# A change to a kernel

A Trainium2 kernel in raw Bass. Each change is traced through the code before it is run; then its result is given, and at the end why.

## The inputs

The reference program's inputs, by name, type and shape:

~~~text
x: float32 [6250, 32]
src: int32 [200000]
dst: int32 [200000]
edge_attr_3: float32 [200000, 3]
edge_weight1: float32 [200000, 1]
L0_gnn_stn1_w: float32 [125, 1, 64]
L0_gnn_stn1_b: float32 [64]
L0_gnn_stn2_w: float32 [125, 64, 64]
L0_gnn_stn2_b: float32 [64]
L0_gnn_stn3_w: float32 [64, 64]
L0_gnn_stn3_b: float32 [64]
L0_gnn_stn4_w: float32 [64, 3]
L0_gnn_stn4_b: float32 [3]
L0_gnn_conv_w: float32 [125, 32, 32]
L0_gnn_conv_b: float32 [32]
L1_gnn_W1: float32 [96, 32]
L1_gnn_b1: float32 [32]
L1_gnn_W2: float32 [32, 32]
L1_gnn_b2: float32 [32]
L1_gnn_W3: float32 [32, 32]
L1_gnn_b3: float32 [32]
L1_gnn_W4: float32 [32, 32]
L1_gnn_b4: float32 [32]
~~~

## The kernel

This version passes the check below. Parts that the changes do not touch are left out, as marked.

~~~python
from contextlib import ExitStack
import numpy as np
import concourse.bass as bass
from concourse import mybir
F32 = mybir.dt.float32
F16 = mybir.dt.float16
BF16 = mybir.dt.bfloat16
I32 = mybir.dt.int32
U32 = mybir.dt.uint32
ALU = mybir.AluOpType
ACT = mybir.ActivationFunctionType
AX = mybir.AxisListType.X
PE, DVE, ACTE, POOL = (mybir.EngineType.PE, mybir.EngineType.DVE, mybir.EngineType.Activation,
                       mybir.EngineType.Pool)
ds = bass.ds
P = 128
N, F, H = 6250, 32, 64
E = 200000
ET = -(-E // (P * 32)) * 32
# ... lines 20 to 22 left out
NA, ND = -(-N // SRC_SB), -(-N // DST_SB)
NBUCK = NA * ND
NBLK = -(-ND * DST_SB // (4 * P)) * 4
FULL_BLK, REST = N // P, N % P
KS, K3 = 5, 125
CH = 16
def chunks_for(buckets):
    tiles = (E + (P - 1) * buckets) // P
# ... lines 31 to 36 left out
GSLOT = 16
GT = P // GSLOT
HI = N // 64 + 1
PAD_NODE = HI * 64 - 1
NCK = -(-(-(-(E + GSLOT * N) // GSLOT)) // (2 * P)) * 2
NTS = NCK * CH
# ... lines 43 to 47 left out
NPAIRS = NCK // 2
BLANK_E = RANKS + GSLOT - E
# ... lines 50 to 56 stand in the diff
FAR = 6.5e7
ROWS, COLS = HI + NA, 64 + ND1
assert ROWS <= P
EPS = 1e-5
assert PAD_NODE >> SRC_SHIFT == NA - 1
# ... lines 62 to 73 left out
    def add(self, ins):
        ins.then_inc(self.sem, 1)
        self.n += 1
# ... lines 77 to 80 left out
    def do(self, ins):
        self.add(ins)
        self.wait()
# ... lines 84 to 104 left out
def split_parts(dve, st, parts, val, rest):
    st.do(dve.tensor_copy(parts[0], val))
    st.do(dve.tensor_tensor(rest, val, parts[0], ALU.subtract))
    st.do(dve.tensor_copy(parts[1], rest))
    st.do(dve.tensor_tensor(rest, rest, parts[1], ALU.subtract))
    st.do(dve.tensor_copy(parts[2], rest))
def program(nc, x, src, dst, attr, wt, stn1_w, stn1_b, stn2_w, stn2_b, stn3_w, stn3_b, stn4_w,
            stn4_b, conv_w, conv_b, W1, b1, W2, b2, W3, b3, W4, b4, out):
    root = ExitStack()
    with root:
        g = Program(nc=nc)
        def sb(name, shape, dt=F32, ctx=root):
            return ctx.enter_context(nc.sbuf_tensor(name, shape, dt))
# ... lines 118 to 127 left out
        g.sb, g.sem = sb, sem
# ... lines 129 to 137 left out
        g.local_rows = nc.dram_tensor("local_rows", (2, NQ * P, P), F16).ap()
        g.edge_rows = nc.dram_tensor("edge_rows", (P * ET, EDGE_W), F32).ap()
        g.edge_idx = nc.dram_tensor("edge_idx", (P * ET,), U32).ap()
        g.bucket_ends = nc.dram_tensor("bucket_ends", (NBUCK,), F32).ap()
        g.tab_b = nc.dram_tensor("tab_b", (NQ * P, 2), I32).ap()
        g.tab_k = nc.dram_tensor("tab_by_kind", (2, NQ * P), I32).ap()
        g.hi_rows = nc.dram_tensor("hi_rows", (2, ET, P), F16).ap()
        g.degrees = nc.dram_tensor("degrees", (NBLK * P, 1), F32).ap()
# ... lines 146 to 152 stand in the diff
        g.iotaf = sb("iotaf", [P, DST_SB])
        g.nodecol_i = sb("nodecol_i", [P, NCOL], I32)
        g.nodecol = sb("nodecol", [P, NCOL])
        g.ident = sb("ident", [P, P])
        g.before = sb("before", [P, P], F16)
# ... lines 158 to 163 left out
        g.node_in = sb("node_in_chunk", [P, NCK])
        g.group_n = sb("group_n", [P, NCK], U32)
        g.base = sb("base_block", [1, NCK], I32)
        g.edge_run, g.near_run = sb("edge_run_of_group", [P, 2, NPAIRS], U32), sb("near_run_of_group", [P, 2, NPAIRS], U32)
        g.left = sb("group_left", [P, 2, NPAIRS])
        with ExitStack() as c:
            g.x, g.h = sb("x_nodes_in", [P, NBLK, F], F32, c), sb("h_nodes_in", [P, NBLK, F], F32, c)
# ... lines 171 to 178 stand in the diff
            g.acc = sb("acc_h2", [P, NBLK, H], F32, c1)
            with ExitStack() as c2:
# ... lines 181 to 192 left out
            g.edges = sb("edges", [P, NT, EDGE_W], F32, c)
# ... lines 194 to 198 left out
def sort_edges(g, c, x, src, dst, attr, wt):
    nc, sem = g.nc, g.sem
    sb = lambda n, s, d=F32: g.sb(n, s, d, c)
# ... lines 202 to 212 left out
    HALF = STEP // 2
# ... lines 214 to 216 left out
        for hot, first, n, of in ((hot_row, 0, HI, hi16), (hot_row, HI, NA, sa16), (hot_col, 0, 64, lo),
                                  (hot_col, 64, ND1, sd16)):
# ... lines 219 to 223 left out
        for q, (bank, at) in enumerate(cells):
# ... lines 225 to 229 left out
    src_i, dst_i, tmp_i = (sbl(n, [P, ET], I32) for n in ("src_i", "dst_i", "tmp_i"))
# ... lines 231 to 234 left out
    rows16 = sbl("rows16_hi", [P, 4, P], F16)
    s_src, s_dst, s_attr, s_wt = sem("s_src_loaded"), sem("s_dst_loaded"), sem("s_attr_loaded"), sem("s_wt_loaded")
# ... lines 237 to 242 left out
    with nc.Block() as block:
        @block.sync
        def _(sp):
# ... lines 246 to 252 left out
            for buf, rows, done in ((attr_in[:, :, :], attr, s_attr), (wt_in[:, :].unsqueeze(2), wt, s_wt)):
                sp.dma_start(buf[0:FULL_E],
                             rows[0:FULL_E * ET, :].rearrange("(p t) k -> p t k", p=FULL_E)).then_inc(done, 16)
                if REST_E:
                    sp.dma_start(buf[FULL_E:FULL_E + 1, 0:REST_E],
                                 rows[FULL_E * ET:E, :].unsqueeze(0)).then_inc(done, 16)
# ... lines 259 to 268 left out
            sp.dma_start(g.group_info.rearrange("(p t) w -> p (t w)", p=P),
                         g.zero512[:, 0:NCK * INFO_W]).then_inc(s_fill, 16)
# ... lines 271 to 276 left out
        def _(pool):
# ... lines 278 to 288 left out
            pool.wait_ge(s_dst, PARTS * 16)
            pool.tensor_copy(row_of[:, :, 3], dst_i[:, :]).then_inc(s_rows, 1)
        @block.scalar
        def _(act):
            act.wait_ge(s_wt, PARTS * 16)
            act.activation(edge[:, :, 2], wt_in[:, :], ACT.Copy).then_inc(s_copied, 1)
# ... lines 295 to 360 left out
    first = sbt("first_group", [HI, 64])
# ... lines 362 to 366 left out
    tiles, tiles_i = sbt("bucket_tiles", [NA, ND]), sbt("bucket_tiles_i", [NA, ND], I32)
# ... lines 368 to 529 left out
    rows = sb("hi_rows_in", [P, 2, 2, STEP * P], F16)
# ... lines 531 to 533 left out
    chosen, chosen_b = sb("chosen", [P, 64, STEP]), sb("chosen_b", [P, ND1, STEP])
# ... lines 535 to 539 left out
    s_row, s_row_free = [sem(f"s_hi_rows{h}") for h in range(2)], sem("s_hi_rows_free")
    s_turned = sem("s_hots_turned")
    s_hots, s_table, s_cnt, s_gat = (sem(n) for n in ("s_hots_s", "s_start_table", "s_counted", "s_places"))
    s_chosen, s_idx, s_idx_b = sem("s_chosen"), sem("s_slot_idx"), sem("s_bucket_idx")
# ... lines 544 to 679 left out
    sb = lambda n, s, d=F32: g.sb(n, s, d, c)
# ... lines 681 to 685 left out
    highest, earlier = sb("highest", [1, INFO_W, NB * P]), sb("earlier", [1, INFO_W, COL])
# ... lines 687 to 813 left out
        self.knots, self.pos, self.ramp = knots, pos, ramp
# ... lines 815 to 843 left out
        sb = lambda n, s, d=F32: g.sb(f"{tag}_{n}", s, d, c)
        self.rows, self.idx = sb("send_rows", [P, DEEP, STEP, EDGE_W]), sb("send_idx", [P, DEEP, STEP], U32)
# ... lines 846 to 854 left out
def first_conv(g, c, stn1_w, stn1_b):
    nc, sem = g.nc, g.sem
    sb = lambda n, s, d=F32: g.sb(n, s, d, c)
    XY, STRIPS, PER = KS * KS, 4, CH // 4
    total, slot_dst = sb("sums1", [P, NBLK, H]), sb("slot_dst_in", [P, NTS])
# ... lines 860 to 872 left out
    low = sbl("member_low", [P, 32])
# ... lines 874 to 876 left out
    s_run, s_taken = sem("s_edge_runs"), sem("s_edge_runs_taken")
    s_real, s_turned, s_turn = sem("s_real_runs"), sem("s_runs_turned"), sem("s_pool_turns_runs")
# ... lines 879 to 882 left out
    s_out, s_hot, s_node, s_added = (sem(n) for n in ("s_group_sums_out", "s_node_hot", "s_node_sums", "s_nodes_added"))
# ... lines 884 to 886 left out
        for half in range(2):
# ... lines 888 to 891 left out
        for left in (1, 0):
            for half in range(2):
                chunk(LOOP - 1 - left, half, 2, left)
    with ExitStack() as c_ps:
# ... lines 896 to 898 left out
        with nc.Block() as block:
# ... lines 900 to 934 left out
            def _(dve):
# ... lines 936 to 951 left out
                def take(m):
# ... lines 953 to 963 left out
                    dve.tensor_copy(slot_dst[:, at], slot_rows[:, 3, :]).then_inc(s_taken, 1)
# ... lines 965 to 983 left out
                def node_hot(k, half):
                    dve.wait_ge(s_node, k + 1)
                    dve.tensor_scalar(hot[:, half, :], g.iotaf[:, 0:2 * P], g.node_in[:, ds(k, 1)], None,
                                      ALU.is_equal).then_inc(s_hot, 1)
                def add(k, half):
                    dve.wait_ge(s_node, k + 3)
                    dve.wait_ge(s_added, k + 1)
                    add_nodes(dve, g, pn[:, half, 0:2 * H], total, k, H).then_inc(s_added, 1)
# ... lines 992 to 1008 left out
            def _(act):
                def make_hats(k, half, pair):
                    act.wait_ge(s_basis, k + 1)
                    act.wait_ge(s_taken, pair + 2)
# ... lines 1013 to 1026 left out
                def keep_planes(k, half):
                    act.wait_ge(s_prod, k + 3)
                    act.wait_ge(s_weighed, k + 1)
                    act.activation(planes[:, half, :, :].rearrange("p g z -> p (g z)"), pa[:, half, 0:PER * GT * KS],
                                   ACT.Copy).then_inc(s_planes, 1)
                def chunk(i, half, made, left):
# ... lines 1033 to 1039 left out
                    act.activation(sums[:, half, :], ph[:, half, 0:H], ACT.Copy).then_inc(s_out, 1)
# ... lines 1041 to 1046 left out
            def _(pe):
                pe.sem_inc(s_node, 2)
                pe.sem_inc(s_added, 1)
# ... lines 1050 to 1065 left out
                def weigh(k, half):
                    pe.wait_ge(s_planes, k + 3)
                    pe.wait_ge(s_out, k + 1)
                    pe.sem_inc(s_pe_turn, 1)
                    for z in range(KS):
                        for strip in range(STRIPS):
                            at = slice(32 * strip, 32 * strip + 32)
                            last = pe.matmul(ph[at, half, 0:H], planes[at, half, :, z], weights[at, z, :],
                                             start=(z == 0), stop=(z == KS - 1))
                    last.then_inc(s_weighed, 1)
                def node_sums(k, half, after):
                    pe.wait_ge(s_out, k + 3)
                    pe.wait_ge(s_hot, k + 1)
                    if after:
                        pe.wait_ge(s_added, k)
# ... lines 1081 to 1084 left out
                def chunk(i, half, made, left):
                    k = i * 2 + half
                    if left >= 1 or half == 0:
                        products(k + 1, 1 - half)
                    weigh(k, half)
                    if made >= 1:
                        node_sums(k - 1, 1 - half, made >= 2)
                products(0, 0)
                all_chunks(pe, chunk)
# ... lines 1094 to 1101 stand in the diff
    s_dve2, s_min, s_exp, s_h1, s_put = sem("s_dve_e"), sem("s_min1"), sem("s_exp1"), sem("s_h1"), sem("s_h1_put")
    with ExitStack() as c_ps:
        pd = c_ps.enter_context(nc.psum_tensor("pd1", [P, 2, 512], F32))
        with nc.Block() as block:
            @block.tensor
            def _(pe):
                pe.wait_ge(s_low, 1)
                for m in range(NTR):
# ... lines 1110 to 1116 stand in the diff
                act.activation(e1[:, :, :], e1[:, :, :], ACT.Exp).then_inc(s_exp, 1)
                for m in range(NTR):
                    n = min(P, NTS - m * P)
# ... lines 1120 to 1126 stand in the diff
                zz = z[:, :, :]
                st.do(dve.tensor_tensor(zz, zz, g.rdeg[:, :].unsqueeze(2).to_broadcast([P, NBLK, H]), ALU.mult))
                st.do(dve.tensor_tensor(zz, zz, b1v[:, :].unsqueeze(1).to_broadcast([P, NBLK, H]), ALU.add))
# ... lines 1130 to 1139 stand in the diff
                dve.sem_inc(s_h1, 1)
            @block.sync
            def _(sp):
                rows = g.h1_rows.rearrange("(b p) f -> p b f", p=P)
                sp.wait_ge(s_h1, 1)
                sp.dma_start(rows[:, :, 0:H], z[:, :, :]).then_inc(s_put, 16)
# ... lines 1146 to 1152 stand in the diff
def second_conv(g, c, w_dram):
    nc, sem = g.nc, g.sem
    sb = lambda n, s, d=F32: g.sb(f"c2_{n}", s, d, c)
    sm = lambda n: sem(f"s_c2_{n}")
    width = H
    KP = P // width
    HALF = CH // 2
    ROUNDS, TR = 4, CH // 4
# ... lines 1161 to 1181 left out
    s_run, s_taken, s_away = sm("near_runs_sent"), sm("near_runs_taken"), sm("near_h_out")
    s_idx, s_tick, s_pe_turn = [sm(f"idx{b}") for b in range(2)], sm("turns"), sm("pe_turns")
    s_basis, s_outer, s_kept, s_used = sm("basis"), sm("outer"), sm("outer_kept"), sm("outer_used")
    s_turned, s_fold, s_y = sm("out_turned"), sm("out_folded"), sm("y")
    s_hot, s_node, s_added = sm("node_hot"), sm("node_sums"), sm("nodes_added")
    pa = c.enter_context(nc.psum_tensor("c2_pa", [P, 4, 512], F32))
    py = c.enter_context(nc.psum_tensor("c2_py", [P, 512], F32))
# ... lines 1189 to 1194 left out
        for half in range(2):
# ... lines 1196 to 1199 left out
        for half in range(2):
# ... lines 1201 to 1204 left out
    with nc.Block() as block:
        @block.sync
        def _(sp):
# ... lines 1208 to 1214 left out
            def keep_h(m):
                sp.wait_ge(s_taken, m + 2)
                sp.dma_start(near_rows[:, ds(m * (2 * CH), 2 * CH), :], near_h[:, :, :]).then_inc(s_away, 16)
            def bring_edges(i, r):
                step = i * DEEP + r
                sp.wait_ge(sending.s_sent[r], i * (STEP * 16) + 16)
                sp.dma_start(sending.rows[:, r, :, :], edge_rows[:, ds(step * STEP, STEP), :]).then_inc(sending.s_in[r], 16)
# ... lines 1222 to 1247 left out
        def _(pool):
# ... lines 1249 to 1259 left out
            def fetch_runs(m, stored):
                for b in range(2):
                    pool.wait_ge(s_stored[b], stored * 16)
                pool.wait_ge(s_taken, m + 1)
# ... lines 1264 to 1300 left out
        def _(dve):
# ... lines 1302 to 1325 left out
            def make_basis(k, half, part):
                st = Steps(dve, s_dve, k * S + BASE + (S - PART if part else 0))
                at = g.edges[:, ds(k * CH + part * HALF, HALF), :]
                tiles = slice(half * CH + part * HALF, half * CH + (part + 1) * HALF)
# ... lines 1330 to 1343 left out
            def add(k):
                dve.wait_ge(s_node, k + 1)
                dve.wait_ge(s_added, k + 1)
                add_nodes(dve, g, pn[:, 0:2 * width], total, k, width).then_inc(s_added, 1)
            def chunk(i, half, first, last):
# ... lines 1349 to 1355 left out
                dve.tensor_scalar(hot[:, :], g.iotaf[:, 0:2 * P], g.node_in[:, ds(k, 1)], None,
                                  ALU.is_equal).then_inc(s_hot, 1)
# ... lines 1358 to 1366 left out
        def _(act):
            def keep(k, half, rnd):
                act.wait_ge(s_outer, k * ROUNDS + (rnd + 1 + 2 * ROUNDS))
# ... lines 1370 to 1374 left out
            def keep_out(k):
                act.wait_ge(s_fold, k + 1)
                act.activation(y[:, :], pf[:, 0:width], ACT.Copy).then_inc(s_y, 1)
            def chunk(i, half, first, last):
# ... lines 1379 to 1388 left out
                act.activation(group_order, strip_order, ACT.Copy).then_inc(s_turned, 1)
# ... lines 1390 to 1394 left out
        def _(pe):
            pe.sem_inc(s_added, 1)
# ... lines 1397 to 1400 left out
            def outer_products(k, half, rnd, loads):
                if rnd % 2 == 0:
                    pe.wait_ge(s_basis, k * 2 + (rnd // 2 + 5))
                pe.wait_ge(s_kept, k * ROUNDS + (rnd + 1))
# ... lines 1405 to 1413 left out
            def weigh(k, half, rnd):
                if rnd == 0:
                    pe.wait_ge(s_kept, k * ROUNDS + (ROUNDS + 1))
                    pe.sem_inc(s_pe_turn, 1)
                for f in range(rnd * width // ROUNDS, (rnd + 1) * width // ROUNDS):
                    n = f % KP
                    last = pe.matmul(py[n * width:(n + 1) * width, 0:P], weights[:, f, :], outer[:, half, f, :],
                                     start=(f < KP), stop=(f >= width - KP))
                if rnd == ROUNDS - 1:
                    last.then_inc(s_used, 1)
            def fold_out(k):
                pe.wait_ge(s_turned, k + 1)
                pe.matmul(pf[:, 0:width], turned[:, :], fold[:, :], start=True, stop=True).then_inc(s_fold, 1)
            def node_sums(k):
                pe.wait_ge(s_y, k + 1)
                pe.wait_ge(s_hot, k + 1)
                pe.wait_ge(s_added, k + 1)
# ... lines 1431 to 1450 left out
def shift_network(g, c, stn2_b, stn3_w, stn3_b, stn4_w, stn4_b):
    nc, sem = g.nc, g.sem
    sb = lambda n, s, d=F32: g.sb(n, s, d, c)
# ... lines 1454 to 1476 left out
    NG = NBLK // 4
# ... lines 1478 to 1484 stand in the diff
    with ExitStack() as c1:
        pt = c1.enter_context(nc.psum_tensor("pt2", [P, 2, 512], F32))
        pd = c1.enter_context(nc.psum_tensor("pd2", [P, 2, 512], F32))
        pf = c1.enter_context(nc.psum_tensor("pf2", [P, 512], F32))
        with nc.Block() as block:
# ... lines 1490 to 1522 left out
            def _(act):
                act.wait_ge(s_w, 64)
                for n in range(NG):
                    act.wait_ge(s_tr, n + 1)
                    act.activation(hT[:, n * 512:(n + 1) * 512], pt[0:H, n % 2, :], ACT.Copy).then_inc(s_hT, 1)
# ... lines 1528 to 1537 left out
            def _(dve):
# ... lines 1539 to 1546 left out
                dve.sem_inc(s_elu, 1)
                dve.wait_ge(s_t, 1)
# ... lines 1549 to 1556 stand in the diff
    sm = lambda n: sem(f"s_c3_{n}")
    KP = P // F
    HALF = CH // 2
    ROUNDS, TR = 4, CH // 4
    LOOP = NCK // 2
# ... lines 1562 to 1564 left out
    pos, away = sb("pos", [P, 2, CH, 3]), sb("knot_distance", [P, 2, CH * 3, KS - 2])
# ... lines 1566 to 1570 left out
    near, bits = sb("near", [P, 2, CH, F]), sb("lane_bits", [P, 3], I32)
# ... lines 1572 to 1574 left out
    turned, y = sb("group_out_turned", [P, P]), sb("group_out", [P, F])
    hot = sb("node_hot", [P, 2 * P])
# ... lines 1577 to 1586 stand in the diff
    s_own_idx = sm("own_idx")
    s_tick, s_pe_turn = sm("turns"), sm("pe_turns")
    s_basis, s_outer, s_kept, s_used = sm("basis"), sm("outer"), sm("outer_kept"), sm("outer_used")
# ... lines 1590 to 1602 stand in the diff
    TAIL = 4
    def all_chunks(eng, chunk):
        for half in range(2):
            chunk(0, half, half == 0, NCK)
        with eng.Fori(0, LOOP - 1 - TAIL // 2) as i:
            for half in range(2):
                chunk(i + 1, half, False, NCK)
# ... lines 1610 to 1614 left out
    with nc.Block() as block:
        @block.sync
        def _(sp):
            sp.wait_ge(s_set, 1)
            sp.dma_start(weights[:, :, :], w_dram).then_inc(s_w, 16)
# ... lines 1620 to 1627 stand in the diff
                    if not last or n < DEEP - 2:
                        sp.wait_ge(s_dst, k + 1)
                        dst_rows(k + 2, n % 2)
# ... lines 1631 to 1634 left out
                    sp.dma_start(sending.rows[:, n, :, :], edge_rows[:, ds(step * STEP, STEP), :]).then_inc(sending.s_in[n], 16)
# ... lines 1636 to 1643 left out
        def _(pool):
# ... lines 1645 to 1647 left out
            with pool.Fori(0, NCK // DEEP) as i:
# ... lines 1649 to 1652 left out
                for n in range(DEEP):
# ... lines 1654 to 1662 left out
                    for q in range(STEP):
                        pool.indirect_dma_start(g.edges_b, bass.IndirectOffsetOnAxis(sending.idx[:, n, q:q + 1], 0),
                                                sending.rows[:, n, q, :], None, bounds_check=last_place,
                                                oob_is_err=False).then_inc(sending.s_sent[n], 16)
            for n in range(DEEP):
                pool.wait_ge(sending.s_sent[n], NCK // DEEP * (STEP * 16) + 16)
        @block.vector
        def _(dve):
# ... lines 1671 to 1677 stand in the diff
            st.do(dve.tensor_tensor(fold[:, :], g.ident[:, 0:F], g.ident[:, F:2 * F], ALU.add))
            for n in range(2, KP):
                st.do(dve.tensor_tensor(fold[:, :], fold[:, :], g.ident[:, n * F:(n + 1) * F], ALU.add))
            part = xy[:, 1, 0:1]
            st.do(dve.tensor_scalar(bits[:, 1:2], g.nodecol_i[:, 0:1], 3, None, ALU.logical_shift_right))
            st.do(dve.tensor_copy(part, bits[:, 1:2]))
            st.do(dve.tensor_scalar(in_tile[:, :], g.iotaf[:, 0:CH], part, None, ALU.is_equal))
# ... lines 1685 to 1693 left out
            dve.sem_inc(s_outer, 2 * ROUNDS)
            dve.sem_inc(s_basis, 4)
            dve.sem_inc(s_wide, 2)
            dve.sem_inc(s_taken, 1)
            dve.sem_inc(s_hats, 2)
            dve.sem_inc(s_chosen, 2)
            BASE, PART = st.n, 2
# ... lines 1701 to 1726 stand in the diff
                dve.tensor_tensor(pos[:, half, :, :], pos[:, half, :, :], own_pos[:, :, :], ALU.subtract).then_inc(s_moved, 1)
                dve.wait_ge(s_moved, k * 2 + 2)
                dve.tensor_scalar(pos[:, half, :, :], pos[:, half, :, :], 0.0, 1.0, ALU.max, ALU.min).then_inc(s_pos, 1)
# ... lines 1730 to 1734 left out
            def take_own(k):
                dve.wait_ge(s_spread, k + 2)
                dve.tensor_copy(own_pos[:, :, :], ps.rearrange("p (t d) -> p t d", d=3)).then_inc(s_taken, 1)
            def make_outer(k, half, part):
                st = Steps(dve, s_dve, k * (2 * PART) + (BASE + part * PART))
                dve.wait_ge(s_hats, k + 3)
                at = g.edges[:, ds(k * CH + part * HALF, HALF), :]
                hat = hats[:, half, :, :].rearrange("p (t d) k -> p t d k", d=3)[:, part * HALF:(part + 1) * HALF, :, :]
                st.add(dve.tensor_tensor(xy[:, :, :].rearrange("p t (a b) -> p t a b", a=KS),
                                         hat[:, :, 0, :].unsqueeze(3).to_broadcast([P, HALF, KS, KS]),
                                         hat[:, :, 1, :].unsqueeze(2).to_broadcast([P, HALF, KS, KS]), ALU.mult))
                st.do(dve.tensor_tensor(real[:, :, :], at[:, :, 3].unsqueeze(2).to_broadcast([P, HALF, 2]),
                                        side[:, :].unsqueeze(1).to_broadcast([P, HALF, 2]), ALU.mult))
            def make_basis(k, half, loads, part):
                hat_z = hats[:, half, :, :].rearrange("p (t d) k -> p t d k", d=3)[:, part * HALF:(part + 1) * HALF, 2, :]
                dve.wait_ge(s_outer, k * ROUNDS + (2 * part + 2 + ROUNDS))
# ... lines 1751 to 1760 left out
            def add(k):
                dve.wait_ge(s_node, k + 1)
                dve.wait_ge(s_added, k + 1)
# ... lines 1764 to 1769 stand in the diff
                    dst_hots(k + 4, half, i + 3)
                if left >= 2:
                    make_outer(k + 2, half, 0)
                    make_basis(k + 2, half, i + 2, 0)
                if left >= 3:
                    choose(k + 3, 1 - half, 1)
                if not first:
                    add(k - 1)
                dve.tensor_scalar(hot[:, :], g.iotaf[:, 0:2 * P], g.node_in[:, ds(k, 1)], None,
                                  ALU.is_equal).then_inc(s_hot, 1)
                if left >= 3:
                    own_shifts(k + 3, 1 - half, i + 2 + half)
                if left >= 2:
                    make_outer(k + 2, half, 1)
                if left >= 3:
                    choose(k + 3, 1 - half, 2)
                    take_own(k + 3)
                if left >= 2:
# ... lines 1788 to 1794 stand in the diff
                for rnd in range(ROUNDS):
                    choose(k, k % 2, rnd)
                own_shifts(k, k % 2, k // 2 + 1)
                take_own(k)
                move(k, k % 2)
# ... lines 1800 to 1806 left out
        def _(act):
            def keep(k, half, rnd):
                act.wait_ge(s_outer, k * ROUNDS + (rnd + 1 + 2 * ROUNDS))
# ... lines 1810 to 1827 left out
            def keep_out(k):
                act.wait_ge(s_fold, k + 1)
                act.activation(y[:, :], pf, ACT.Copy).then_inc(s_y, 1)
            def chunk(i, half, first, left):
                k = i * 2 + half
                if left >= 1:
                    act.wait_ge(s_used, k + 1)
                for rnd in range(ROUNDS):
                    if left >= 1:
                        keep(k + 1, 1 - half, rnd)
                    if rnd == 0 and not first:
                        keep_out(k - 1)
                    if rnd == 0 and left >= 2:
                        make_hats(k + 2, half)
                act.wait_ge(s_used, k + 2)
                act.activation(group_order, strip_order, ACT.Copy).then_inc(s_turned, 1)
# ... lines 1844 to 1846 left out
            for rnd in range(ROUNDS):
# ... lines 1848 to 1851 left out
        def _(pe):
            pe.sem_inc(s_added, 1)
# ... lines 1854 to 1856 left out
            pe.sem_inc(s_got, 2 * ROUNDS)
            pe.wait_ge(s_set, 1)
            pe.wait_ge(s_w, 16)
            def gather(k, half, rnd):
                if rnd == 0:
# ... lines 1862 to 1874 stand in the diff
                pe.matmul(ps, of_group[:, :], own_wide[:, :, :].rearrange("p t d -> p (t d)"),
                          start=True, stop=True).then_inc(s_spread, 1)
            def outer_products(k, half, rnd):
                if rnd % 2 == 0:
                    pe.wait_ge(s_basis, k * 2 + (rnd // 2 + 5))
                pe.wait_ge(s_kept, k * ROUNDS + (rnd + 1))
                pe.sem_inc(s_pe_turn, 1)
                for j in range(TR):
                    q = rnd * TR + j
                    for r in range(4):
                        at = slice(32 * r, 32 * r + 32)
                        last = pe.matmul(pa[0:K3, r, 0:TR * P].rearrange("p (e f j s) -> p e f j s", e=REP, j=TR, s=2)[:, :, :, j, :],
                                         basis[at, q // HALF, q % HALF, :],
                                         apart[at, q // HALF, q % HALF, :, :].unsqueeze(1)
                                         .to_broadcast([32, REP, F, 2]),
                                         start=True, stop=True)
                last.then_inc(s_outer, 1)
            def weigh(k, half, rnd):
                if rnd == 0:
                    pe.wait_ge(s_kept, k * ROUNDS + (ROUNDS + 1))
                    pe.sem_inc(s_pe_turn, 1)
                for f in range(rnd * F // ROUNDS, (rnd + 1) * F // ROUNDS):
                    n = f % KP
                    last = pe.matmul(py[n * F:(n + 1) * F, 0:P], weights[:, f, :], outer[:, half, f, :],
                                     start=(f < KP), stop=(f >= F - KP))
                if rnd == ROUNDS - 1:
                    last.then_inc(s_used, 1)
            def fold_out(k, taken):
                pe.wait_ge(s_turned, k + 1)
                pe.wait_ge(s_taken, taken)
                pe.wait_ge(s_added, k + 1)
                pe.matmul(pf, turned[:, :], fold[:, :], start=True, stop=True).then_inc(s_fold, 1)
            def node_sums(k):
                pe.wait_ge(s_y, k + 1)
                pe.wait_ge(s_hot, k + 1)
                pe.wait_ge(s_added, k + 1)
# ... lines 1911 to 1914 left out
            def chunk(i, half, first, left):
                k = i * 2 + half
# ... lines 1917 to 1922 stand in the diff
                        node_sums(k - 1)
                    weigh(k, half, rnd)
                    if left >= 3:
                        gather(k + 3, 1 - half, rnd)
                        if rnd == 2:
                            spread(k + 3)
# ... lines 1929 to 1934 stand in the diff
            all_chunks(pe, chunk)
            fold_out(NCK - 1, NCK + 1)
            node_sums(NCK - 1)
def end_first_layer(g, c, conv_b):
    nc, sem = g.nc, g.sem
    sb = lambda n, s, d=F32: g.sb(n, s, d, c)
# ... lines 1941 to 1964 left out
def bucket_rows(g, c):
    nc, sem = g.nc, g.sem
    rows16 = g.sb("rows16", [P, 2, P], F16, c)
    rest = g.sb("h_rest", [P, NBLK, F], F32, c)
# ... lines 1969 to 1971 left out
    with nc.Block() as block:
        @block.sync
        def _(sp):
# ... lines 1975 to 1977 left out
            sp.dma_start(g.edges[:, :, :], g.edges_b.rearrange("(p t) w -> p t w", p=P)).then_inc(s_edges, 16)
            for m in range(2 * NQ):
# ... lines 1980 to 1982 left out
                sp.dma_start(g.local_rows[kind, q * P:q * P + n, :], rows16[0:n, m % 2, :]).then_inc(s_rows_out, 16)
# ... lines 1984 to 1990 left out
        def _(act):
            for m in range(2 * NQ):
# ... lines 1993 to 1996 left out
                act.activation(rows16[0:n, m % 2, :], ptr[0:n, m % 2, 0:P], ACT.Copy).then_inc(s_tr16, 1)
        @block.tensor
        def _(pe):
            pe.wait_ge(s_edges, 16)
            for m in range(2 * NQ):
# ... lines 2002 to 2005 left out
                pe.transpose(ptr[0:n, m % 2, 0:P], g.edges[:, q * P:q * P + n, kind], g.ident[:, :]).then_inc(s_tr, 1)
# ... lines 2007 to 2011 left out
def second_layer(g, c, W1, b1, W2, b2, W3, b3, W4, b4, out):
    nc, sem = g.nc, g.sem
    sb = lambda n, s, d=F32: g.sb(n, s, d, c)
    NJ = DST_SB // P
    assert SRC_SB == DST_SB
    SH = CH // 2
# ... lines 2018 to 2028 left out
    with ExitStack() as c_ps:
        bufs = ExitStack()
        sb1 = lambda n, s, d=F32: g.sb(n, s, d, bufs)
        rows = sb1("rows3", [P, 2, 2, SH * P], F16)
# ... lines 2033 to 2035 left out
        prod, rest = sb1("msg3", [P, 2, SH, 2 * F]), sb1("msg_rest3", [P, 2, SH, 2 * F])
        low = sb1("msg_low3", [P, 2, SH, 2 * F], BF16)
# ... lines 2038 to 2046 left out
        s_row = [sem(f"s_rows3{h}") for h in range(2)]
# ... lines 2048 to 2230 left out
    STACK = P // F
# ... lines 2232 to 2238 left out
    pt = c.enter_context(nc.psum_tensor("pt4", [P, 2, 512], F32))
    pd = c.enter_context(nc.psum_tensor("pd4", [P, 4, 512], F32))
# ... lines 2241 to 2243 left out
    with nc.Block() as block:
        @block.sync
        def _(sp):
            stores = 0
            for s in range(SUPERS):
                sp.wait_ge(s_res, s + 1)
                first, end = s * 4 * STACK, min((s + 1) * 4 * STACK, FULL_BLK)
# ... lines 2251 to 2315 left out
        def _(dve):
            def add_up(s):
                dve.wait_ge(s_back, s + 1)
                first, n = s * 4 * STACK, stacked(s)
# ... lines 2320 to 2350 left out
~~~

## The check

Each version is built for the chip and then run in the instruction-level simulator with its race detector on. The run must end, and the outputs must be finite and agree with the reference within bounds. A version can fail by a data race, a semaphore race, a deadlock, NaN or inf, wrong values, a read of memory that it has not written, or a refusal by the build. The simulator fills memory that was never written with NaN and refuses most reads of bytes that still belong to an earlier tile. The race detector takes semaphore waits and drains, with what follows from them, as order. Queue order serves between TensorE's matmuls and transposes, except in the row-tile case below; on another engine it does not order a compute instruction's write after an earlier compute instruction's read, whatever the distance. It also counts as data races, when nothing orders them, two engines on one PSUM bank and 32-partition quadrant, reads included; two matmuls from different row tiles of one tiling mode into one bank and quadrant; and two Pool instructions in which different Q7 cores both read or both write the same 16 partitions, the cores being counted from each operand's start partition. A wait on an engine's compute instruction covers its earlier compute instructions. Most reads of SBUF or PSUM bytes last written under another tensor's name are refused, padding included.

## Change 1, to the kernel above

~~~diff
--- before.py
+++ after.py
@@ -50,7 +50,10 @@
 STEP = 8
 DEEP = 4
 ND1 = NBLK * P // DST_SB + 1
-HB = NBLK // 2
+LOW = 4
+HB = NBLK // LOW
+TROW = HB * 9
+assert NBLK % LOW == 0 and TROW <= P and LOW * P <= 512
 STEPS = ET // STEP
 EARLY = STEPS // DEEP // 4 * DEEP
 assert (STEPS - EARLY) // DEEP == NCK // DEEP and NCK % DEEP == 0
@@ -146,7 +149,7 @@
         g.group_info = nc.dram_tensor("group_info", (NCK * P, INFO_W), F32).ap()
         g.h1_rows = nc.dram_tensor("h1_rows", (NBLK * P, H + F), F32).ap()
         g.near_h = nc.dram_tensor("near_h", (P * NTS, F), F32).ap()
-        g.dst_rows = nc.dram_tensor("dst_rows", (NTS, P), F16).ap()
+        g.dst_rows = nc.dram_tensor("dst_rows", (2, NTS, P), F16).ap()
         g.t_rows = nc.dram_tensor("t_rows", (NBLK * P, 4), F32).ap()
         g.iota = sb("iota", [P, DST_SB], I32)
         g.iota16 = sb("iota16", [P, DST_SB], F16)
@@ -171,8 +174,7 @@
             sort_edges(g, c, x, src, dst, attr, wt)
         recycle()
         g.edges = sb("slot_edges", [P, NTS + 2 * CH, ROW_W], F32)
-        g.dst_hi = sb("dst_hi", [P, NTS], F16)
-        g.tparts = sb("t_parts", [P, 3, 2, 3 * HB], BF16)
+        g.tparts = sb("t_parts", [P, LOW, HB, 3, 3], BF16)
         with ExitStack() as c1:
             first_conv(g, c1, stn1_w, stn1_b)
         with ExitStack() as c1:
@@ -1094,8 +1096,9 @@
                 node_sums(NCK - 1, 1, True)
     loop_bufs.close()
     NTR = -(-NTS // P)
-    dst_i, part_i, low = sb("slot_dst", [P, NTS], I32), sb("slot_dst_part", [P, NTS], I32), sb("slot_dst_low", [P, NTS])
-    rows16 = sb("rows16_dst", [P, 4, P], F16)
+    dst_i, part_i = sb("slot_dst", [P, NTS], I32), sb("slot_dst_part", [P, NTS], I32)
+    low_high = sb("slot_dst_low_high", [P, 2, NTS])
+    rows16 = sb("rows16_dst", [P, 4, 2, P], F16)
     s_low, s_turn, s_turn16, s_out_rows = sem("s_dst_low"), sem("s_dst_turned"), sem("s_dst_rows16"), [
         sem(f"s_dst_rows_out{n}") for n in range(4)]
     z, e1 = total, sb("e1", [P, NBLK, H])
@@ -1110,7 +1113,9 @@
                     n = min(P, NTS - m * P)
                     if m >= 2:
                         pe.wait_ge(s_turn16, m - 1)
-                    pe.transpose(pd[0:n, m % 2, 0:P], low[:, m * P:m * P + n], g.ident[:, :]).then_inc(s_turn, 1)
+                    pe.transpose(pd[0:n, m % 2, 0:P], low_high[:, 0, m * P:m * P + n], g.ident[:, :])
+                    pe.transpose(pd[0:n, m % 2, P:2 * P], low_high[:, 1, m * P:m * P + n],
+                                 g.ident[:, :]).then_inc(s_turn, 1)
             @block.scalar
             def _(act):
                 act.wait_ge(s_min, 1)
@@ -1120,7 +1125,7 @@
                     act.wait_ge(s_turn, m + 1)
                     if m >= 4:
                         act.wait_ge(s_out_rows[m % 4], m // 4 * 16)
-                    act.activation(rows16[0:n, m % 4, :], pd[0:n, m % 2, 0:P], ACT.Copy).then_inc(s_turn16, 1)
+                    act.activation(rows16[0:n, m % 4, :, :], pd[0:n, m % 2, 0:2 * P].rearrange("p (k e) -> p k e", k=2), ACT.Copy).then_inc(s_turn16, 1)
             @block.vector
             def _(dve):
                 st = Steps(dve, s_dve2)
@@ -1130,10 +1135,10 @@
                 def exp():
                     dve.sem_inc(s_min, 1)
                     st.do(dve.tensor_copy(dst_i[:, :], slot_dst[:, :]))
-                    st.do(dve.tensor_scalar(part_i[:, :], dst_i[:, :], 2 * P - 1, None, ALU.bitwise_and))
-                    st.add(dve.tensor_copy(low[:, :], part_i[:, :]))
-                    st.do(dve.tensor_scalar(dst_i[:, :], dst_i[:, :], 8, None, ALU.logical_shift_right))
-                    st.do(dve.tensor_copy(g.dst_hi[:, :], dst_i[:, :]))
+                    st.do(dve.tensor_scalar(part_i[:, :], dst_i[:, :], LOW * P - 1, None, ALU.bitwise_and))
+                    st.add(dve.tensor_copy(low_high[:, 0, :], part_i[:, :]))
+                    st.do(dve.tensor_scalar(dst_i[:, :], dst_i[:, :], 9, None, ALU.logical_shift_right))
+                    st.do(dve.tensor_copy(low_high[:, 1, :], dst_i[:, :]))
                     dve.sem_inc(s_low, 1)
                     dve.wait_ge(s_exp, 1)
                 elu_nodes(dve, st, zz, e1[:, :, :], exp)
@@ -1146,7 +1151,8 @@
                 for m in range(NTR):
                     n = min(P, NTS - m * P)
                     sp.wait_ge(s_turn16, m + 1)
-                    sp.dma_start(g.dst_rows[m * P:m * P + n, :], rows16[0:n, m % 4, :]).then_inc(s_out_rows[m % 4], 16)
+                    sp.dma_start(g.dst_rows[:, m * P:m * P + n, :].rearrange("k t e -> t k e"),
+                                 rows16[0:n, m % 4, :, :]).then_inc(s_out_rows[m % 4], 16)
                 for m in range(4):
                     sp.wait_ge(s_out_rows[m], -(-(NTR - m) // 4) * 16)
                 sp.wait_ge(s_put, 16)
@@ -1478,7 +1484,7 @@
     hT, h3 = sb("h2T", [H, NBLK * P]), sb("h3", [H, NBLK * P])
     e3 = hT
     w3, b3, w4, b4 = sb("w3", [H, H]), sb("b3", [H, 1]), sb("w4", [H, 3]), sb("b4", [P, 3])
-    t, rest = sb("t", [P, NBLK, 4]), sb("t_rest", [P, 2, HB, 3])
+    t, rest = sb("t", [P, NBLK, 4]), sb("t_rest", [P, LOW, HB, 3])
     s_w, s_tr, s_hT, s_d3, s_h3 = sem("s_w34"), sem("s_tr2"), sem("s_hT"), sem("s_dense3"), sem("s_h3pre")
     s_dve, s_min, s_exp, s_elu, s_t = sem("s_dve_h"), sem("s_min3"), sem("s_exp3"), sem("s_elu3"), sem("s_t")
     s_ht, s_put = sem("s_ht_rows"), sem("s_ht_put")
@@ -1549,8 +1555,8 @@
                 st.do(dve.tensor_tensor(t[:, :, 0:3], pf[:, 0:NBLK * 3].rearrange("p (b f) -> p b f", f=3),
                                         b4[:, :].unsqueeze(1).to_broadcast([P, NBLK, 3]), ALU.add))
                 dve.sem_inc(s_ht, 1)
-                split_parts(dve, st, [g.tparts[:, k, :, :].rearrange("p b (h d) -> p b h d", d=3) for k in range(3)],
-                            t[:, :, 0:3].rearrange("p (h b) d -> p b h d", b=2), rest[:, :, :, :])
+                split_parts(dve, st, [g.tparts[:, :, :, k, :] for k in range(3)],
+                            t[:, :, 0:3].rearrange("p (h b) d -> p b h d", b=LOW), rest[:, :, :, :])
 def third_conv(g, c, x, w_dram):
     nc, sem = g.nc, g.sem
     sb = lambda n, s, d=F32: g.sb(f"c3_{n}", s, d, c)
@@ -1577,10 +1583,11 @@
     own_idx = sb("own_idx", [P, DEEP], U32)
     own, own_wide, own_pos = sb("own_shift", [P, 2, 4]), sb("own_wide", [P, CH, 3]), sb("own_pos", [P, CH, 3])
     in_tile, of_group = sb("in_tile", [P, CH]), sb("of_group", [P, P])
-    rows = sb("dst_rows_in", [P, 2, CH * P], F16)
-    hot_lo = sb("dst_hot", [P, 2, 2, CH * P], BF16)
-    hot_hi, num_hi = sb("dst_hot_hi", [P, 2, CH, HB], F16), sb("dst_num_hi", [P, CH, HB], F16)
-    chosen, moved = sb("t_chosen", [P, CH, HB, 3]), sb("t_of_dst", [P, CH, 3])
+    rows = sb("dst_rows_in", [P, 2, 2, CH * P], F16)
+    hot_lo, hot_hi = sb("dst_hot", [P, 2, LOW, CH * P], BF16), sb("dst_hot_hi", [P, 2, CH * P], BF16)
+    high, third, lane_i = sb("dst_high_of_lane", [P, 1]), sb("third_of_lane", [P, 1]), sb("lane_i", [P, 2], I32)
+    coord = sb("coordinate_of_lane", [P, 3], BF16)
+    chosen = sb("t_chosen", [P, CH * P], BF16)
     s_w, s_set, s_dve = sm("w"), sm("set"), sm("dve")
     s_x = sm("x_again")
     s_back, s_row, s_own = ([sm(f"{n}{h}") for h in range(2)] for n in ("near_in", "dst_rows", "own_shifts_sent"))
@@ -1590,13 +1597,14 @@
     s_turned, s_fold, s_y = sm("out_turned"), sm("out_folded"), sm("y")
     s_hot, s_node, s_added = sm("node_hot"), sm("node_sums"), sm("nodes_added")
     s_wide, s_spread, s_taken = sm("own_wide"), sm("own_spread"), sm("own_taken")
-    s_dst, s_got, s_chosen, s_sum, s_moved = (sm(n) for n in ("dst_hots", "t_gathered", "t_chosen", "t_summed", "moved"))
+    s_dst, s_got, s_chosen, s_sum, s_moved = (sm(n) for n in ("dst_hots", "t_gathered", "t_chosen", "t_of_dst", "moved"))
     s_pos, s_away, s_hats = sm("pos"), sm("knot_distance"), sm("hats")
     pa = c.enter_context(nc.psum_tensor("c3_pa", [P, 4, 512], F32))
     py = c.enter_context(nc.psum_tensor("c3_py", [P, 512], F32))
     pt = c.enter_context(nc.psum_tensor("c3_pt", [P, 2, 512], F32))
     small = c.enter_context(nc.psum_tensor("c3_small", [P, 512], F32))
     pf, pn, ps = small[:, 0:F], small[:, F:3 * F], small[:, 3 * F:3 * F + CH * 3]
+    moved = small[:, 3 * F + CH * 3:3 * F + 2 * CH * 3]
     by_round = outer[:, :, :, :].rearrange("p h f (r n e) -> p h r n f e", r=4, n=ROUNDS)
     group_order = turned[:, :].rearrange("p (a r s) -> p a r s", r=4, s=2)
     strip_order = py[:, 0:P].rearrange("p (r a s) -> p a r s", r=4, s=2)
@@ -1620,8 +1628,8 @@
             sp.dma_start(g.x[:, 0:FULL_BLK, :], x[0:FULL_BLK * P, :].rearrange("(b p) f -> p b f", p=P)).then_inc(s_x, 16)
             sp.dma_start(g.x[0:REST, FULL_BLK, :], x[FULL_BLK * P:N, :]).then_inc(s_x, 16)
             def dst_rows(k, half):
-                sp.dma_start(rows[:, half, :], g.dst_rows[ds(k * CH, CH), :].rearrange("t e -> (t e)").unsqueeze(0)
-                             .to_broadcast([P, CH * P])).then_inc(s_row[half], 16)
+                sp.dma_start(rows[:, half, :, :], g.dst_rows[:, ds(k * CH, CH), :].rearrange("k t e -> k (t e)")
+                             .unsqueeze(0).to_broadcast([P, 2, CH * P])).then_inc(s_row[half], 16)
             def four_chunks(i, last):
                 for n in range(DEEP):
                     k = i * DEEP + n
@@ -1671,7 +1679,13 @@
             st = Steps(dve, s_dve)
             st.add(dve.memset(total[:, :, :], 0.0))
             st.add(dve.memset(g.x[:, :, :], 0.0))
-            st.do(dve.tensor_copy(num_hi[:, :, :], g.iota16[:, 0:HB].unsqueeze(1).to_broadcast([P, CH, HB])))
+            for n, (value, factor) in enumerate(((high, 57.0), (third, 171.0))):
+                st.do(dve.tensor_scalar(value[:, :], g.nodecol[:, 0:1], factor, None, ALU.mult))
+                st.do(dve.tensor_copy(lane_i[:, n:n + 1], value[:, :]))
+                st.do(dve.tensor_scalar(lane_i[:, n:n + 1], lane_i[:, n:n + 1], 9, None, ALU.logical_shift_right))
+                st.do(dve.tensor_copy(value[:, :], lane_i[:, n:n + 1]))
+            st.do(dve.tensor_scalar(third[:, :], third[:, :], -3.0, g.nodecol[:, 0:1], ALU.mult, ALU.add))
+            st.do(dve.tensor_scalar(coord[:, :], g.iotaf[:, 0:3], third[:, :], None, ALU.is_equal))
             st.do(dve.tensor_scalar(bits[:, 0:1], g.nodecol_i[:, 0:1], 4, 1, ALU.logical_shift_right, ALU.bitwise_and))
             st.do(dve.tensor_copy(side[:, 1:2], bits[:, 0:1]))
             st.do(dve.tensor_scalar(side[:, 0:1], side[:, 1:2], -1.0, 1.0, ALU.mult, ALU.add))
@@ -1701,26 +1715,20 @@
             def dst_hots(k, half, filled):
                 dve.wait_ge(s_row[half], filled * 16)
                 dve.wait_ge(s_got, k * ROUNDS + 4)
-                for b in range(2):
-                    dve.tensor_scalar(hot_lo[:, half, b, :], rows[:, half, :], g.nodecol[:, b:b + 1], None, ALU.is_equal)
-                dve.tensor_tensor(hot_hi[:, half, :, :], num_hi[:, :, :],
-                                  g.dst_hi[:, ds(k * CH, CH)].unsqueeze(2).to_broadcast([P, CH, HB]),
+                for b in range(LOW):
+                    dve.tensor_scalar(hot_lo[:, half, b, :], rows[:, half, 0, :], g.nodecol[:, b:b + 1], None, ALU.is_equal)
+                dve.tensor_scalar(hot_hi[:, half, :], rows[:, half, 1, :], high[:, :], None,
                                   ALU.is_equal).then_inc(s_dst, 1)
             def choose(k, half, rnd):
                 dve.wait_ge(s_dst, k + 1)
                 dve.wait_ge(s_got, k * ROUNDS + (rnd + 1 + 2 * ROUNDS))
-                tiles = slice(rnd * TR, (rnd + 1) * TR)
-                dve.tensor_tensor(chosen[:, tiles, :, :].rearrange("p j h d -> p (j h) d"),
-                                  pt[:, rnd % 2, 0:TR * HB * 3].rearrange("p (n d) -> p n d", d=3),
-                                  hot_hi[:, half, tiles, :].rearrange("p j h -> p (j h)").unsqueeze(2)
-                                  .to_broadcast([P, TR * HB, 3]), ALU.mult).then_inc(s_chosen, 1)
+                slots = slice(rnd * TR * P, (rnd + 1) * TR * P)
+                dve.tensor_tensor(chosen[0:TROW, slots], pt[0:TROW, rnd % 2, :], hot_hi[0:TROW, half, slots],
+                                  ALU.mult).then_inc(s_chosen, 1)
             def move(k, half):
-                dve.wait_ge(s_chosen, k * ROUNDS + (ROUNDS + 2))
-                dve.tensor_reduce(moved[:, :, :], chosen[:, :, :, :].rearrange("p t h d -> p t d h"), AX,
-                                  ALU.add).then_inc(s_sum, 1)
                 dve.wait_ge(s_sum, k + 1)
                 dve.wait_ge(s_hats, k + 1)
-                dve.tensor_tensor(pos[:, half, :, :], g.edges[:, ds(k * CH, CH), 0:3], moved[:, :, :],
+                dve.tensor_tensor(pos[:, half, :, :], g.edges[:, ds(k * CH, CH), 0:3], moved.rearrange("p (t d) -> p t d", d=3),
                                   ALU.add).then_inc(s_moved, 1)
                 dve.wait_ge(s_moved, k * 2 + 1)
                 dve.wait_ge(s_taken, k + 2)
@@ -1764,6 +1772,8 @@
                 add_nodes(dve, g, pn, total, k, F).then_inc(s_added, 1)
             def chunk(i, half, first, left):
                 k = i * 2 + half
+                if left >= 2 and not first:
+                    move(k + 2, half)
                 if left >= 3:
                     choose(k + 3, 1 - half, 0)
                 if left >= 4:
@@ -1788,7 +1798,6 @@
                     make_basis(k + 2, half, i + 2, 1)
                 if left >= 3:
                     choose(k + 3, 1 - half, 3)
-                    move(k + 3, 1 - half)
             dst_hots(0, 0, 1)
             for k in range(3):
                 dst_hots(k + 1, (k + 1) % 2, (k + 1) // 2 + 1)
@@ -1862,13 +1871,18 @@
                     pe.wait_ge(s_dst, k + 1)
                 pe.wait_ge(s_chosen, k * ROUNDS + (rnd + 1))
                 pe.sem_inc(s_pe_turn, 1)
-                for j in range(TR):
-                    t = rnd * TR + j
-                    for n in range(6):
-                        last = pe.matmul(pt[:, rnd % 2, j * 3 * HB:(j + 1) * 3 * HB],
-                                         hot_lo[:, half, n // 3, t * P:(t + 1) * P], g.tparts[:, n % 3, n // 3, :],
-                                         start=(n == 0), stop=(n == 5))
+                for b in range(LOW):
+                    last = pe.matmul(pt[0:TROW, rnd % 2, :], g.tparts[:, b, :, :, :].rearrange("p h k d -> p (h k d)"),
+                                     hot_lo[:, half, b, rnd * TR * P:(rnd + 1) * TR * P],
+                                     start=(b == 0), stop=(b == LOW - 1))
                 last.then_inc(s_got, 1)
+            def coordinates(k):
+                pe.wait_ge(s_chosen, k * ROUNDS + (ROUNDS + 2))
+                pe.wait_ge(s_moved, k * 2)
+                for t in range(CH):
+                    last = pe.matmul(moved[:, t * 3:(t + 1) * 3], chosen[0:TROW, t * P:(t + 1) * P], coord[0:TROW, :],
+                                     start=True, stop=True)
+                last.then_inc(s_sum, 1)
             def spread(k):
                 pe.wait_ge(s_wide, k + 3)
                 pe.wait_ge(s_taken, k + 1)
@@ -1917,6 +1931,8 @@
                 for rnd in range(ROUNDS):
                     if left >= 1:
                         outer_products(k + 1, 1 - half, rnd)
+                    if rnd == 0 and left >= 2 and not first:
+                        coordinates(k + 2)
                     if rnd == 0 and not first:
                         fold_out(k - 1, k + 4 if left >= 2 else NCK + 1)
                     if rnd == 1 and not first:
@@ -1929,6 +1945,7 @@
             for k in range(3):
                 for rnd in range(ROUNDS):
                     gather(k, k % 2, rnd)
+                coordinates(k)
                 spread(k)
             for rnd in range(ROUNDS):
                 outer_products(0, 0, rnd)
~~~

### Trace

1. Hunks in order.
 - Constants: `LOW = 4`, `HB = NBLK // LOW`, `TROW = HB * 9`, with asserts.
 - `g.dst_rows` becomes `(2, NTS, P)`. `g.dst_hi` goes; `g.tparts` becomes `[P, LOW, HB, 3, 3]`.
 - first_conv: `low_high` holds the low nine bits and the high part. Two transposes go into one `pd` bank; `rows16` and its DMA carry both.
 - shift_network: `rest` and `split_parts` take the new layout.
 - third_conv buffers: `rows`, `hot_lo` and `hot_hi` grow; `high`, `third`, `lane_i` and `coord` are new; `chosen` is bf16; `moved` moves from SBUF into PSUM `small`.
 - third_conv code: setup arithmetic, `dst_hots`, `choose`, `move`, `gather`, new `coordinates` on TensorE, and `move(k + 2)` at the start of the Vector chunk.

2. Sizes. NCK: (200000 + 16·6250)/16 = 18750; /256 rounds up to 74, doubled is 148, so NTS = 2368. `DST_SB` is left out; NBLK = 52 would give HB = 13 and TROW = 117, and the assert bounds TROW at 128 in any case. One gather output is TR·P = 4·128 = 512 fp32 columns, exactly one bank. `small` uses 32 + 64 + 48 + 48 = 192 columns of 512. PSUM banks in third_conv: 4 + 1 + 2 + 1 = 8.

3. Space. `rows` grows 8 KiB and `hot_lo` 16 KiB; `hot_hi` becomes 8 KiB; `dst_hi` returns 4736 bytes. The other buffers are left out, so no total can be formed. `nodecol[:, b:b+1]` now reaches column 3, and `NCOL` is left out; this remains open.

4. Lane arithmetic. Is 57·p >> 9 equal to p//9? Lane 8: 456 gives 0. Lane 9: 513 gives 1. Lane 116: 6612 gives 12. Lane 117: 6669 gives 13. Lane 125: 7125 gives 13. For 171: lane 2 gives 342, so 0; lane 3 gives 513, so 1; lane 116 gives 19836, so 38. `third` becomes p − 3·(p//3) = p mod 3. The row order `(h k d)` makes the row number 9h + 3k + d, which matches both `high` and `coord`. The steps use `st.do`, which waits.

5. Values. `dst_i` & 511 and >> 9 give block low = b·128 + p and h; node block 4h + b matches `"p (h b) d -> p b h d", b=LOW`. Both row values are exact in fp16. Each slot has one hot (b, p), so each PSUM row receives one bf16 value, and a 0/1 product keeps it exact in bf16 `chosen`. `coord` then sums three parts in fp32. The arithmetic holds.

6. first_conv transposes. Both go to bank m % 2 from TensorE; only the second increments, and a wait on it covers the first. `pe.wait_ge(s_turn16, m - 1)` orders the reuse of the bank after ScalarE's read at m−2. `s_out_rows[m % 4]` still guards `rows16`. Nothing is found there.

7. WAR on `chosen`: can `choose(k + 3, ..., 0)` overwrite what `coordinates(k + 2)` reads? `move(k + 2)` stands first in the Vector chunk and waits `s_sum` ≥ k+3, posted by the last of those matmuls. For k = 0, move(2) was run in the prologue. The same wait covers `hot_hi`: coordinates waited for all four chooses of k+2 before dst_hots(k+4) rewrites that half.

8. Does `coordinates(k + 2)` enter bank `small` safely? It waits `s_chosen` ≥ 4(k+2)+6. With the start value 2 that `move`'s old wait implies, this means all four chooses of k+2. On the Vector queue, add(k−2) and take_own(k+2) come before `choose(k + 2, ..., 3)` in chunk k−1, so the wait covers these reads. ScalarE's keep_out(k−2) read `pf`; node_sums(k−2) waited `s_y` ≥ k−1 earlier on the TensorE queue. `s_moved` ≥ 2(k+2) covers move(k+1). Entry is ordered.

9. Does the bank's next writer wait for the read of `moved`? TensorE chunk k at rnd 0 issues outer_products(k+1), `coordinates(k + 2)`, then `fold_out(k - 1, k + 4 ...)`, which writes `pf = small[:, 0:F]`, all 128 partitions. VectorE, once `s_sum` ≥ k+3, runs the add in move(k+2), reading `moved = small[:, 3 * F + CH * 3:...]` in that bank.
 Take k = 1, the first chunk with `not first`. coordinates(3) raises `s_sum` to 4 and move(3) may start. fold_out(0) waits three things:
 - `s_turned` ≥ 1: ScalarE's work at the end of chunk 0, which follows `s_used` ≥ 2 and needs nothing from move(3).
 - `s_taken` ≥ 5: one initial plus take_own(0) to take_own(3). take_own(3) is in Vector chunk 0, before `choose(3, ..., 3)`, so before move(3).
 - `s_added` ≥ 1: the initial `pe.sem_inc(s_added, 1)`.
 No wait depends on move(3), and the printed `fold_out` is complete. All three can already be met when coordinates finishes, so fold_out's write and move's read are unordered.

10. Could an earlier TensorE wait serve? outer_products(2, rnd 0) precedes coordinates(3), while move(3) needs coordinates(3), so no earlier wait can include that read. A middle trip, k = 70: fold_out(69) waits `s_turned` ≥ 70, `s_taken` ≥ 74 and `s_added` ≥ 70; move(72) follows all their sources on the Vector queue. At the end, left < 2 stops coordinates, but the race has been there since k = 1. Column distance does not help: the Trainium skill's PSUM page counts any two engines on one bank and quadrant at once, disjoint columns included.

11. Prologue: coordinates(k) then spread(k), both TensorE writes. take_own(k) waits `s_spread`, and move(k) follows on VectorE; coordinates(k+1) waits `s_moved` ≥ 2(k+1). That part is ordered, so the fault begins in the loop.

12. Deadlock? move(k+2) needs coordinates(k+2), which needs outer_products(k+1, rnd 0): the basis from Vector chunk k−1 and ScalarE's earlier keeps. make_hats(k+2) follows keep_out(k−1), which needs fold_out(k−1), and that needs `s_turned` from chunk k−1. No cycle appears in the printed lines.

13. Weighing: the values and the waits hold, but fold_out against move on bank `small` has no order on any schedule, from chunk 1 on. The open points (SBUF total, `NCOL`) could only fail earlier at build. The forecast is a data race on a PSUM bank, TensorE's write of `pf` against VectorE's read of `moved`.

Verdict before the run: it fails with a data race (chance of passing: 5 in 100).

### Result

The version failed with a data race.

~~~text
PsumBankConflict: PSUM bank conflict (core 0): DVE READ(c3_small) and the earlier PE WRITE(c3_small) both use PSUM bank 7, partitions 0-31, and nothing orders them: the earlier instruction is PE instruction #33375 and engine DVE is only synchronized with PE instructions through #33374.
Prior Instruction I-7316 :  PE Matmult wait:S[s_c3_nodes_added]>=1 out=[dt.float32@c3_small_set:[[512, 128], [1, 32]]] in=[dt.float32@c3_fold_set:[[32, 128], [1, 32]], dt.float32@c3_group_out_turned_set:[[128, 128], [1, 128]]] start_tensor_calc=True stop_tensor_calc=True tile_size=(128, 128) tile_position=(0, 0)  update:S[s_c3_out_folded]++1
Current Instruction I-6115 : DVE TensorTensor wait:S[s_c3_hats]>=4 out=[dt.float32@c3_pos_set+48:[[96, 128], [1, 48]]] in=[dt.float32@slot_edges_set+192:[[9600, 128], [4, 16], [1, 3]], dt.float32@c3_small_set+144:[[512, 128], [1, 48]]] op=AluOpType.add  update:S[s_c3_moved]++1
~~~

## Trying a fix

Step 9 found it, at k = 1. The earlier PE write, `s_c3_nodes_added` >= 1, is fold_out(0); the current DVE read, `s_c3_hats` >= 4 and c3_small_set+144, is move(3)'s add. DVE knows PE only through #33374, just short of fold_out(0)'s #33375.

~~~diff
--- before.py
+++ after.py
@@ -1935,4 +1935,6 @@
                         coordinates(k + 2)
                     if rnd == 0 and not first:
+                        if left >= 2:
+                            pe.wait_ge(s_moved, k * 2 + 5)
                         fold_out(k - 1, k + 4 if left >= 2 else NCK + 1)
                     if rnd == 1 and not first:
~~~

The first `s_moved` increment of move(k + 2) makes 2(k + 2) + 1 = 2k + 5, so `fold_out` now follows the read. Later writers of `small` follow on the TensorE queue, and spread(3) waits for own_shifts(3), after move(2). That move needs `coordinates(k + 2)`, issued already, and work of chunk k - 1, so no cycle shows. No buffer is added. Left-out lines and a hidden second race or wrong values remain the risk. Chance of passing: 84 in 100.

The patched version passed the check.

The run confirms the cure: the added wait takes in the add of `move(k + 2)` and no later instruction, the simulated run ended without deadlock, and the values held; the patched version was not run on a chip. It gives up the overlap of `fold_out` with that add, and `weigh`, queued behind, waits too. That spread(3) follows own_shifts(3) rests on left-out lines.

## Why change 1 failed

The rule that decides is the check's: two engines on one PSUM bank and 32-partition quadrant need an order, reads included, whatever the columns. Before the change `moved` was a buffer in SBUF, so `move` did not touch this bank.

A chip would be harmed where the two overlap in time: the Trainium skill's PSUM page reports `PSUM_COLLISION` and wrong read data, disjoint columns included (this kernel on a chip: not run).

The trace in hindsight. The forecast of a data race was right, and step 9 decided it. One clause is false: step 10 has `move(72)` follow all the sources of the waits of `fold_out(69)` on the Vector queue, but `s_turned` is raised by ScalarE. It needs nothing from the move, as step 9 says of chunk 0, so the conclusion holds.

Step 9 stops at the first writer. In the failing version `node_sums(k - 1)` on TensorE and the ScalarE read in `keep_out(k - 1)` use the same bank and equally have no printed wait that orders them after `move(k + 2)`. In the patched version both come after `fold_out`, the first by queue order and its wait on `s_y`, the second by its wait on `s_fold`, so one wait serves all three.

Step 3 left space and `NCOL` open; both versions got past the build, so neither stopped them. The `NBLK` of 52 in step 2 was conditional and decided nothing. The patched version keeps the arithmetic of steps 4 and 5 unchanged and its outputs agreed with the reference within bounds; it also ran to its end, as step 12 expected of the waits then printed.

To carry over. When a buffer moves from SBUF into spare columns of a shared PSUM bank, list each access to that bank in the same partition quadrants by every engine, and check that waits order each one before or after every new write or read by another engine, since disjoint columns give no protection.
